# Second layer norm shared between ScalarE and VectorE ahead of the 32×32 block transposes, with the FFN weights re-laid for the resulting contraction order

A Trainium2 kernel in raw Bass, reviewed for correctness before it was run.

## The reference

~~~python
import numpy as np
import jax
import jax.numpy as jnp
def _softmax(x, axis=-1):
    return jax.nn.softmax(x, axis=axis)
def _gelu(x):
    return jax.nn.gelu(x, approximate=True)
def _silu(x):
    return jax.nn.silu(x)
def _sigmoid(x):
    return jax.nn.sigmoid(x)
def _layernorm(x, axis=-1, eps=1e-05):
    m = jnp.mean(x, axis=axis, keepdims=True)
    v = jnp.var(x, axis=axis, keepdims=True)
    return (x - m) / jnp.sqrt(v + eps)
def _scatter_add(tgt, idx, src, axis=0):
    return tgt.at[idx].add(src)
def _segment_sum(src, seg, n):
    return jax.ops.segment_sum(src, seg, n)
kernel_name = 'mk_xattn_ffn_d1_seqx_r2_228e2e'
def setup_inputs(seed: int=0):
    np.random.seed(seed)
    _w = jnp.asarray
    def _rec_inputs():
        import jax
        import jax.numpy as jnp
        _rk = jax.random.key(seed)
        x = -0.000125 + 0.9999 * jax.random.normal(jax.random.fold_in(_rk, 1), (8, 1024, 1024), jnp.float32)
        _lenS = 1024 - jax.random.randint(jax.random.fold_in(_rk, 7), (8,), 0, max(1, 1024 // 4) + 1, jnp.int32)
        _lenS2 = 64 - jax.random.randint(jax.random.fold_in(_rk, 8), (8,), 0, max(1, 64 // 4) + 1, jnp.int32)
        _ctx_2048P = jax.random.normal(jax.random.fold_in(_rk, 11), (8, 16, 1024), jnp.float32)
        _ctx_2048c = jax.random.dirichlet(jax.random.fold_in(_rk, 511), 0.3 * jnp.ones((16,), jnp.float32), (8, 64))
        _ctx_2048t = jnp.einsum('bsk,bkd->bsd', _ctx_2048c, _ctx_2048P)
        _ctx_2048t = _ctx_2048t * jax.lax.rsqrt(jnp.mean(jnp.square(_ctx_2048t)) + 1e-12) * 0.953939
        ctx_2048 = -0.000514642 + 1.00011 * (_ctx_2048t + 0.3 * jax.random.normal(jax.random.fold_in(_rk, 611), (8, 64, 1024), jnp.float32))
        _validS = jnp.arange(1024)[None, :] < _lenS[:, None]
        _validS2 = jnp.arange(64)[None, :] < _lenS2[:, None]
        _causal = jnp.tril(jnp.ones((1024, 1024), dtype=bool))
        mask_BxS2_bk0 = jnp.logical_not(jnp.broadcast_to(_validS2[:, :], (8, 64)))
        return (x, ctx_2048, mask_BxS2_bk0)
    x, ctx_2048, mask_BxS2_bk0 = _rec_inputs()
    def _L0_xattn_setup():
        import jax, jax.numpy as jnp
        import numpy as np
        key = jax.random.key(seed)
        k1, k2, k3 = jax.random.split(key, 3)
        B, S, D, M = (8, 1024, 1024, 128)
        hidden_states = jax.random.normal(k1, (B, S, D), dtype=jnp.float32)
        memory_tokens = jax.random.normal(k2, (B, M, D), dtype=jnp.float32)
        memory_mask = jax.random.randint(k3, (B, M), 0, 2).astype(jnp.bool_)
        return {'hidden_states': hidden_states, 'memory_tokens': memory_tokens, 'memory_mask': memory_mask}
    _L0_xattn_all = _L0_xattn_setup()
    _L0_xattn_in = {k: v for k, v in _L0_xattn_all.items() if k in ()}
    del _L0_xattn_all
    def _L0_ffn_setup():
        import jax, jax.numpy as jnp
        import numpy as np
        NUM_EXPERTS = 8
        RANK = 16
        TOP_K = 2
        SCALING = 32.0 / RANK
        IN_F = 1024
        OUT_F = 1024
        key = jax.random.key(seed)
        k1, k2, k3, k4, k5 = jax.random.split(key, 5)
        B, T = (4, 1024)
        x = jax.random.normal(k1, (B, T, IN_F), dtype=jnp.float32)
        bound_w = 1.0 / np.sqrt(IN_F)
        weight = jax.random.uniform(k2, (OUT_F, IN_F), jnp.float32, -bound_w, bound_w)
        lora_A = jax.random.uniform(k3, (NUM_EXPERTS, RANK, IN_F), jnp.float32, -bound_w, bound_w)
        lora_B = 0.02 * jax.random.normal(k4, (NUM_EXPERTS, OUT_F, RANK), dtype=jnp.float32)
        router_w = jax.random.uniform(k5, (NUM_EXPERTS, IN_F), jnp.float32, -bound_w, bound_w)
        return {'x': x, 'weight': weight, 'lora_A': lora_A, 'lora_B': lora_B, 'router_w': router_w}
    _L0_ffn_all = _L0_ffn_setup()
    _L0_ffn_in = {k: v for k, v in _L0_ffn_all.items() if k in ('weight', 'lora_A', 'lora_B', 'router_w')}
    del _L0_ffn_all
    return {'x': x, 'ctx_2048': ctx_2048, 'mask_BxS2_bk0': mask_BxS2_bk0, 'L0_ffn_weight': _L0_ffn_in['weight'], 'L0_ffn_lora_A': _L0_ffn_in['lora_A'], 'L0_ffn_lora_B': _L0_ffn_in['lora_B'], 'L0_ffn_router_w': _L0_ffn_in['router_w']}
def reference(x, ctx_2048, mask_BxS2_bk0, L0_ffn_weight, L0_ffn_lora_A, L0_ffn_lora_B, L0_ffn_router_w):
    import jax
    import jax.numpy as jnp
    def _L0_xattn_ref(hidden_states, memory_tokens, memory_mask):
        import jax, jax.numpy as jnp
        import numpy as np
        B, S, D = hidden_states.shape
        scale = 1.0 / jnp.sqrt(jnp.asarray(D, hidden_states.dtype))
        scores = jnp.einsum('bsd,bmd->bsm', hidden_states, memory_tokens) * scale
        neg_inf = jnp.asarray(-1e+30, scores.dtype)
        scores = jnp.where(memory_mask[:, None, :], scores, neg_inf)
        attn = jax.nn.softmax(scores, axis=-1)
        readout = jnp.einsum('bsm,bmd->bsd', attn, memory_tokens)
        valid_b = jnp.any(memory_mask, axis=-1)
        out = jnp.where(valid_b[:, None, None], readout, jnp.zeros_like(readout))
        return out
    def _L0_ffn_ref(x, weight, lora_A, lora_B, router_w):
        import jax, jax.numpy as jnp
        import numpy as np
        NUM_EXPERTS = 8
        RANK = 16
        TOP_K = 2
        SCALING = 32.0 / RANK
        IN_F = 1024
        OUT_F = 1024
        B, T, D = x.shape
        N = B * T
        base = jnp.einsum('btd,od->bto', x, weight)
        logits = jnp.einsum('btd,ed->bte', x, router_w)
        probs = jax.nn.softmax(logits, axis=-1)
        topk_vals, topk_idx = jax.lax.top_k(probs, TOP_K)
        topk_vals = topk_vals / topk_vals.sum(axis=-1, keepdims=True)
        w_dense = jnp.zeros((N, NUM_EXPERTS), dtype=x.dtype).at[jnp.arange(N)[:, None], topk_idx.reshape(N, TOP_K)].set(topk_vals.reshape(N, TOP_K))
        x_flat = x.reshape(N, D)
        Ax = jnp.einsum('nd,erd->ner', x_flat, lora_A)
        expert_out = jnp.einsum('ner,ne,eor->no', Ax, w_dense, lora_B) * SCALING
        return base + expert_out.reshape(B, T, OUT_F)
    x = x + _L0_xattn_ref(_layernorm(x, axis=-1), ctx_2048, mask_BxS2_bk0)
    x = x + _L0_ffn_ref(_layernorm(x, axis=-1), L0_ffn_weight, L0_ffn_lora_A, L0_ffn_lora_B, L0_ffn_router_w)
    return x
_drawn_inputs = setup_inputs
def setup_inputs(seed=0):
    import zlib
    import numpy as np
    out = dict(_drawn_inputs(seed))
    spreads = {}
    factors = {}
    for name, (base, spread) in spreads.items():
        noise = np.random.default_rng([zlib.crc32(name.encode()), seed]).standard_normal(out[name].shape)
        drawn = base * np.exp(spread * noise) if base else spread * noise
        out[name] = jnp.asarray(drawn.astype(out[name].dtype))
    for name, factor in factors.items():
        out[name] = (out[name] * factor).astype(out[name].dtype)
    return out
~~~

## The kernel before

This version gave wrong values:

~~~text
output 0 (8, 1024, 1024): relative error 5.966e-01 (under 2e-2 is asked for); farthest at (0, 54, 54): -0.7243840098381042 for 16.288236618041992
~~~

~~~python
import concourse.bass as bass
from concourse import mybir
from contextlib import ExitStack
def xattn_lora_moe_kernel(
    nc: bass.Bass,
    x_in: bass.AP,
    xT_in: bass.AP,
    ctx_in: bass.AP,
    mask_in: bass.AP,
    wT_in: bass.AP,
    bT_in: bass.AP,
    out: bass.AP,
):
    f32 = mybir.dt.float32
    f32r = mybir.dt.float32r
    u8 = mybir.dt.uint8
    u32 = mybir.dt.uint32
    ALU = mybir.AluOpType
    ACT = mybir.ActivationFunctionType
    AX = mybir.AxisListType
    P = 128
    NT, _, D = x_in.shape
    NB, M, _ = ctx_in.shape
    ER, O = bT_in.shape
    WC = wT_in.shape[2]
    LR = WC - O
    E = LR - ER
    R = ER // E
    C = D // P
    HC = C // 2
    H = 512
    TPB = NT // NB
    T2 = 2 * P
    XS = 4
    Q = 4
    QP = P // Q
    EPS = 1e-5
    SCALING = 2.0
    SCALE = float(D) ** -0.5
    MASKED = 1e30
    assert D == 2 * H and O == 2 * H and M * 2 == P and ER == P and TPB % XS == 0
    SIDE = WC // 6 * 2
    W0 = O - 2 * SIDE
    GROUPS = [(0, W0 + LR), (W0 + LR, SIDE), (W0 + LR + SIDE, SIDE)]
    OUTS = [(0, W0), (W0, SIDE), (W0 + SIDE, SIDE)]
    G = len(GROUPS)
    WPARTS = 4
    CP = C // WPARTS
    def count(tile, per, more=0):
        b, j = tile
        return b * (TPB * per) + (j * per + more)
    def after(tile, n):
        return (tile[0], tile[1] + n)
    def exists(tile):
        return not isinstance(tile[0], int) or tile[0] * TPB + tile[1] < NT
    def slot(tile):
        return tile[1] % XS
    def pairs(tile, per, more=0):
        b, j = tile
        return b * (TPB // 2 * per) + (j // 2 * per + more)
    stack = ExitStack()
    with stack:
        def sb(name, shape, dt=f32):
            return stack.enter_context(nc.sbuf_tensor(name, shape, dt))
        def ps(name, shape):
            return stack.enter_context(nc.psum_tensor(name, shape, f32))
        def sem(name):
            return stack.enter_context(nc.semaphore(name))
        w_hi = sb("w_hi", [P, C, WC], f32r)
        w_lo = sb("w_lo", [P, C, WC], f32r)
        b_hi = sb("b_hi", [P, O], f32r)
        b_lo = sb("b_lo", [P, O], f32r)
        w_raw = [sb(f"w_raw{i}", [P, C, GROUPS[0][1]]) for i in range(2)]
        b_raw = sb("b_raw", [P, O])
        ctxT = sb("ctxT", [P, C, 2 * M], f32r)
        ctx_hi = sb("ctx_hi", [P, D], f32r)
        ctx_lo = sb("ctx_lo", [P, D], f32r)
        ctx_raw = sb("ctx_raw", [P, D])
        ctx_centred = sb("ctx_centred", [P, D])
        ctx_stats = sb("ctx_stats", [P, 12])
        ctx_mean_var = sb("ctx_mean_var", [P, 2])
        mask_raw = sb("mask_raw", [P, M], u8)
        mask_f = sb("mask_f", [P, M])
        mask_bias = sb("mask_bias", [P, M])
        any_valid = sb("any_valid", [P, 1])
        x = sb("x", [P, XS, D])
        xn2 = sb("xn2", [P, Q, D // Q])
        xT_raw = sb("xT_raw", [P, 2, C, T2])
        xT_hi = sb("xT_hi", [P, C, T2], f32r)
        xT_lo = sb("xT_lo", [P, C, T2], f32r)
        sT = sb("sT", [P, T2])
        x2T = sb("x2T", [P, C, P])
        xT2_hi = sb("xT2_hi", [P, 2, C, P], f32r)
        xT2_lo = sb("xT2_lo", [P, 2, C, P], f32r)
        ident = sb("ident", [P, P])
        iota8 = sb("iota8", [P, E])
        neg_half = sb("neg_half", [P, 1])
        stats1 = sb("stats1", [P, 12])
        mean_var1 = sb("mean_var1", [P, 2])
        var_eps1 = sb("var_eps1", [P, 1])
        rstd1 = sb("rstd1", [P, 1])
        stats2 = sb("stats2", [P, 12])
        mean_var2 = sb("mean_var2", [P, 2])
        var_eps2 = sb("var_eps2", [P, 1])
        rstd2 = sb("rstd2", [P, 1])
        neg_mean2 = sb("neg_mean2", [P, 1])
        shift2 = sb("shift2", [P, 1])
        s_part = sb("s_part", [P, M])
        s_all = sb("s_all", [P, M])
        neg_max = sb("neg_max", [P, 1])
        e_all = sb("e_all", [P, M])
        e_split = sb("e_split", [P, 2 * M], f32r)
        e_sum = sb("e_sum", [P, 1])
        e_inv = sb("e_inv", [P, 1])
        e_scale = sb("e_scale", [P, 1])
        eT = sb("eT", [P, P], f32r)
        top8 = sb("top8", [P, 8])
        top8_at = sb("top8_at", [P, 8], u32)
        top2_at = sb("top2_at", [P, 2])
        gate_num = sb("gate_num", [P, 2])
        gate_den = sb("gate_den", [P, 1])
        gate_inv = sb("gate_inv", [P, 1])
        gate = sb("gate", [P, 2])
        gate_a = sb("gate_a", [P, E])
        gate_b = sb("gate_b", [P, E])
        w_dense = sb("w_dense", [P, E])
        h = sb("h", [P, ER])
        hT_hi = sb("hT_hi", [P, P], f32r)
        hT_lo = sb("hT_lo", [P, P], f32r)
        base_ps = [[ps(f"base_ps{g}_{k}", [P, H]) for k in range(2 if g == 0 else 1)] for g in range(G)]
        s_ps = ps("s_ps", [P, H])
        h_ps = ps("h_ps", [P, H])
        ro_ps = ps("ro_ps", [P, D])
        st_ps = ro_ps[:, 0:2 * M]
        et_ps = ro_ps[:, H:H + P]
        def base_bank(tile, g):
            return base_ps[g][tile[1] % len(base_ps[g])]
        def lr_ps(tile):
            return base_bank(tile, 0)[:, W0:W0 + LR]
        def half(t, i):
            return t[:, i * H:(i + 1) * H]
        def chunks(t, i):
            return t[:, i * HC:(i + 1) * HC, :].rearrange("p c n -> p (c n)")
        def both_rows(t, i):
            return half(t, i).rearrange("p (c k m) -> p c k m", c=HC, k=2)[:, :, 0, :]
        def c_half(t, i):
            return t[:, i * HC:(i + 1) * HC, :]
        def w_columns(t, g):
            c0, n = GROUPS[g]
            return t[:, :, c0:c0 + n]
        def w_part(t, g, r):
            return w_columns(t, g)[:, r * CP:(r + 1) * CP, :]
        def raw_part(g, r):
            return w_raw[g % 2][:, r * CP:(r + 1) * CP, 0:GROUPS[g][1]]
        x_loaded = [sem(f"x_loaded{s}") for s in range(XS)]
        stored = [sem(f"stored{s}") for s in range(XS)]
        xT_loaded = [sem(f"xT_loaded{i}") for i in range(2)]
        ctx_loaded = [sem(f"ctx_loaded{i}") for i in range(3)]
        w_loaded = [sem(f"w_loaded{g}") for g in range(G)]
        b_loaded = sem("b_loaded")
        constants_ready = sem("constants_ready")
        ident_zeroed = sem("ident_zeroed")
        waits_alone = sem("waits_alone")
        w_hi_done = [sem(f"w_hi_done{g}") for g in range(G)]
        w_split = [sem(f"w_split{g}") for g in range(G)]
        b_hi_done = sem("b_hi_done")
        b_split = sem("b_split")
        ctx_step = sem("ctx_step")
        ctxT_done = sem("ctxT_done")
        ctxT_hi_done = sem("ctxT_hi_done")
        ctxT_split = sem("ctxT_split")
        ctx_hi_done = sem("ctx_hi_done")
        ctx_split = sem("ctx_split")
        mask_step = sem("mask_step")
        ln1_step = sem("ln1_step")
        rstd1_done = sem("rstd1_done")
        xT_hi_done = sem("xT_hi_done")
        xT_split = sem("xT_split")
        sT_done = sem("sT_done")
        sT_copied = sem("sT_copied")
        scores_done = sem("scores_done")
        softmax_step = sem("softmax_step")
        exp_done = sem("exp_done")
        e_split_done = sem("e_split_done")
        eT_done = sem("eT_done")
        eT_copied = sem("eT_copied")
        readout_done = sem("readout_done")
        x1_done = sem("x1_done")
        ln2_step = sem("ln2_step")
        rstd2_done = sem("rstd2_done")
        neg_mean2_done = sem("neg_mean2_done")
        shift2_done = sem("shift2_done")
        xn2_done = sem("xn2_done")
        x2T_done = sem("x2T_done")
        x2T_hi_done = sem("x2T_hi_done")
        x2T_split = sem("x2T_split")
        lr_done = sem("lr_done")
        router_step = sem("router_step")
        gate_exp_done = sem("gate_exp_done")
        h_done = sem("h_done")
        hT_done = sem("hT_done")
        hT_hi_done = sem("hT_hi_done")
        hT_split = sem("hT_split")
        base_done = sem("base_done")
        FREE = 2 * G
        out_done = sem("out_done")
        block = stack.enter_context(nc.Block())
        def w_low(engine, g, r):
            engine.wait_ge(w_hi_done[g], r + 1)
            engine.tensor_tensor(w_part(w_lo, g, r), raw_part(g, r), w_part(w_hi, g, r).bitcast(f32),
                                 ALU.subtract).then_inc(w_split[g], 1)
        @block.sync
        def _(sp):
            def load_x(tile):
                b, j = tile
                sp.dma_start(x[:, slot(tile), :], x_in[b * TPB + j]).then_inc(x_loaded[slot(tile)], 16)
            def load_xT(tile):
                b, j = tile
                k = j // 2 % 2
                sp.dma_start(xT_raw[:, k], xT_in[b * (TPB // 2) + j // 2]).then_inc(xT_loaded[k], 16)
            def load_ctx(b):
                sp.dma_start(ctx_raw[0:M, :], ctx_in[b]).then_inc(ctx_loaded[0], 16)
                sp.dma_start(ctx_raw[M:P, :], ctx_in[b]).then_inc(ctx_loaded[1], 16)
                sp.dma_start(mask_raw[:, :], mask_in[b].partition_broadcast(P)).then_inc(ctx_loaded[2], 16)
            def load_w(g):
                c0, n = GROUPS[g]
                sp.dma_start(w_raw[g % 2][:, :, 0:n], wT_in[:, :, c0:c0 + n]).then_inc(w_loaded[g], 16)
            load_ctx(0)
            load_xT((0, 0))
            load_x((0, 0))
            load_w(0)
            load_w(1)
            load_x((0, 1))
            load_xT((0, 2))
            sp.wait_ge(w_split[0], WPARTS)
            load_w(2)
            load_x((0, 2))
            sp.dma_start(b_raw[:, :], bT_in).then_inc(b_loaded, 16)
            load_x((0, 3))
            def step(tile):
                b, j = tile
                if j % 2 == 0 and exists(after(tile, 4)):
                    sp.wait_ge(xT_split, pairs(tile, 2, 2))
                    load_xT(after(tile, 4))
                sp.wait_ge(out_done, count(tile, G, FREE + G))
                sp.dma_start(out[b * TPB + j], x[:, slot(tile), :]).then_inc(stored[slot(tile)], 16)
                if exists(after(tile, XS)):
                    sp.wait_ge(stored[slot(tile)], b * (16 * TPB // XS) + 16 * (j // XS + 1))
                    load_x(after(tile, XS))
                if j == 0 and exists((b, TPB)):
                    sp.wait_ge(ctx_split, b + 1)
                    sp.wait_ge(mask_step, b * 3 + 3)
                    load_ctx(b + 1)
            with sp.Fori(0, NB - 1) as b:
                for j in range(TPB):
                    step((b, j))
            for j in range(TPB):
                step((NB - 1, j))
            for s in range(XS):
                sp.wait_ge(stored[s], 16 * NT // XS)
        @block.gpsimd
        def _(pool):
            pool.memset(ident[:, :], 0.0).then_inc(ident_zeroed, 1)
            pool.wait_ge(ident_zeroed, 1)
            pool.affine_select(out=ident[:, :], in_=ident[:, :], compare_op=ALU.not_equal, fill=1.0,
                               base=0, pattern=[[-1, P]], channel_multiplier=1).then_inc(constants_ready, 1)
            for e in range(E):
                pool.memset(iota8[:, e:e + 1], float(e)).then_inc(constants_ready, 1)
            pool.memset(gate_num[:, 0:1], 1.0).then_inc(constants_ready, 1)
            pool.memset(neg_half[:, :], -0.5).then_inc(constants_ready, 1)
            pool.wait_ge(constants_ready, E + 3)
            def rstd(tile, var_eps, out_, steps, done):
                pool.wait_ge(steps, count(tile, 4, 4))
                pool.tensor_tensor(out_[:, :], var_eps[:, :], neg_half[:, :], ALU.pow).then_inc(done, 1)
            def norm1(tile):
                rstd(tile, var_eps1, rstd1, ln1_step, rstd1_done)
            def norm2(tile):
                rstd(tile, var_eps2, rstd2, ln2_step, rstd2_done)
                pool.wait_ge(neg_mean2_done, count(tile, 1, 1))
                pool.wait_ge(rstd2_done, count(tile, 1, 1))
                pool.tensor_tensor(shift2[:, :], neg_mean2[:, :], rstd2[:, :], ALU.mult).then_inc(shift2_done, 1)
            def step(tile):
                if exists(after(tile, 2)):
                    norm1(after(tile, 2))
                if exists(after(tile, 1)):
                    norm2(after(tile, 1))
            norm1((0, 0))
            norm2((0, 0))
            norm1((0, 1))
            for r in range(WPARTS):
                w_low(pool, G - 1, r)
            with pool.Fori(0, NB - 1) as b:
                for j in range(TPB):
                    step((b, j))
            for j in range(TPB):
                step((NB - 1, j))
        @block.scalar
        def _(act):
            def ctxT_high(b):
                for i in range(2):
                    act.wait_ge(ctxT_done, b * 2 + i + 1)
                    act.copy(ctxT[:, i * HC:(i + 1) * HC, 0:M], both_rows(ro_ps, i)).then_inc(ctxT_hi_done, 1)
            def ctx_high(b):
                act.wait_ge(ctx_loaded[0], b * 16 + 16)
                act.wait_ge(ctx_loaded[1], b * 16 + 16)
                act.wait_ge(readout_done, count((b, 0), 2))
                act.copy(ctx_hi[:, :], ctx_raw[:, :]).then_inc(ctx_hi_done, 1)
            def xT_high(tile, i):
                b, j = tile
                k = j // 2 % 2
                act.wait_ge(xT_loaded[k], b * (16 * TPB // 4) + 16 * (j // 4 + 1))
                act.wait_ge(sT_done, pairs(tile, 1))
                act.copy(c_half(xT_hi, i), c_half(xT_raw[:, k], i)).then_inc(xT_hi_done, 1)
            def sT_copy(tile):
                act.wait_ge(sT_done, pairs(tile, 1, 1))
                act.wait_ge(scores_done, count(tile, 1))
                act.copy(sT[:, :], s_ps[:, 0:T2]).then_inc(sT_copied, 1)
            def softmax_exp(tile):
                act.wait_ge(softmax_step, count(tile, 5, 3))
                act.wait_ge(e_split_done, count(tile, 1))
                act.wait_ge(x1_done, count(tile, 2))
                act.wait_ge(eT_done, count(tile, 1))
                act.activation(e_all[:, :], s_all[:, :], ACT.Exp, bias=neg_max[:, :],
                               accum_out=e_sum[:, :]).then_inc(exp_done, 1)
                act.activation(e_split[:, 0:M], s_all[:, :], ACT.Exp, bias=neg_max[:, :]).then_inc(exp_done, 1)
            def eT_copy(tile):
                act.wait_ge(eT_done, count(tile, 1, 1))
                act.wait_ge(readout_done, count(tile, 2))
                act.copy(eT[:, :], et_ps).then_inc(eT_copied, 1)
            def norm2(tile, g):
                rows = slice(g * QP, (g + 1) * QP)
                if g == 0:
                    act.wait_ge(shift2_done, count(tile, 1, 1))
                for a in range(Q):
                    act.activation(xn2[a * QP:(a + 1) * QP, g, :], x[rows, slot(tile), a * (D // Q):(a + 1) * (D // Q)],
                                   ACT.Identity, bias=shift2[rows, :], scale=rstd2[rows, :]).then_inc(xn2_done, 1)
            def x2T_high(tile):
                act.wait_ge(x2T_done, count(tile, Q, Q))
                for i in range(2):
                    act.copy(chunks(xT2_hi[:, tile[1] % 2], i), chunks(x2T, i)).then_inc(x2T_hi_done, 1)
            def gate_exp(tile):
                act.wait_ge(router_step, count(tile, 9, 1))
                act.activation(gate_num[:, 1:2], top8[:, 0:1], ACT.Exp, bias=top8[:, 1:2],
                               scale=-1.0).then_inc(gate_exp_done, 1)
            def hT_high(tile):
                act.wait_ge(hT_done, count(tile, 1, 1))
                act.copy(hT_hi[:, :], h_ps[:, 0:P]).then_inc(hT_hi_done, 1)
            def w_high(g, r):
                act.wait_ge(w_loaded[g], 16)
                act.copy(w_part(w_hi, g, r), raw_part(g, r)).then_inc(w_hi_done[g], 1)
            def step(tile):
                b, j = tile
                nxt, nxt2 = after(tile, 1), after(tile, 2)
                if exists(after(tile, 2 + j % 2)):
                    xT_high(after(tile, 2 + j % 2), 1 - j % 2)
                if exists(nxt):
                    eT_copy(nxt)
                gate_exp(tile)
                if j == TPB - 3 and exists((b, TPB)):
                    ctxT_high(b + 1)
                if exists(nxt):
                    for g in range(Q):
                        norm2(nxt, g)
                        if g == Q - 2 and j % 2 == 0 and exists(nxt2):
                            sT_copy(nxt2)
                        if g == Q - 2:
                            hT_high(tile)
                    x2T_high(nxt)
                else:
                    hT_high(tile)
                if exists(nxt2):
                    softmax_exp(nxt2)
                if j == TPB - 2 and exists((b, TPB)):
                    ctx_high(b + 1)
            act.wait_ge(constants_ready, E + 3)
            ctx_high(0)
            xT_high((0, 0), 0)
            ctxT_high(0)
            xT_high((0, 0), 1)
            w_high(0, 0)
            w_high(0, 1)
            sT_copy((0, 0))
            w_high(0, 2)
            softmax_exp((0, 0))
            w_high(0, 3)
            eT_copy((0, 0))
            for r in range(WPARTS):
                w_high(1, r)
            for g in range(Q):
                norm2((0, 0), g)
            x2T_high((0, 0))
            softmax_exp((0, 1))
            xT_high((0, 2), 0)
            for r in range(WPARTS):
                w_high(2, r)
            act.wait_ge(b_loaded, 16)
            act.copy(b_hi[:, :], b_raw[:, :]).then_inc(b_hi_done, 1)
            with act.Fori(0, NB - 1) as b:
                for j in range(TPB):
                    step((b, j))
            for j in range(TPB):
                step((NB - 1, j))
        @block.vector
        def _(dve):
            def mask(b):
                dve.wait_ge(ctx_loaded[2], b * 16 + 16)
                dve.tensor_copy(mask_f[:, :], mask_raw[:, :]).then_inc(mask_step, 1)
                dve.wait_ge(mask_step, b * 3 + 1)
                dve.tensor_scalar(mask_bias[:, :], mask_f[:, :], -1.0, MASKED, ALU.add, ALU.mult)\
                   .then_inc(mask_step, 1)
                dve.reduce_max(any_valid[:, :], mask_f[:, :], AX.X).then_inc(mask_step, 1)
            def ctx_centre(b):
                dve.wait_ge(ctx_loaded[0], b * 16 + 16)
                dve.wait_ge(ctx_loaded[1], b * 16 + 16)
                for i in range(2):
                    dve.bn_stats(ctx_stats[:, 6 * i:6 * i + 6], half(ctx_raw, i)).then_inc(ctx_step, 1)
                dve.wait_ge(ctx_step, b * 4 + 2)
                dve.sem_inc(waits_alone, 1)
                dve.bn_aggr(ctx_mean_var[:, :], ctx_stats[:, :]).then_inc(ctx_step, 1)
                dve.wait_ge(ctx_step, b * 4 + 3)
                dve.tensor_scalar(ctx_centred[:, :], ctx_raw[:, :], ctx_mean_var[:, 0:1], None, ALU.subtract)\
                   .then_inc(ctx_step, 1)
            def ctxT_low(b):
                for i in range(2):
                    c = slice(i * HC, (i + 1) * HC)
                    dve.wait_ge(ctxT_hi_done, b * 2 + i + 1)
                    dve.tensor_tensor(ctxT[:, c, M:2 * M], both_rows(ro_ps, i), ctxT[:, c, 0:M].bitcast(f32),
                                      ALU.subtract).then_inc(ctxT_split, 1)
            def ctx_low(b):
                dve.wait_ge(ctx_hi_done, b + 1)
                dve.tensor_tensor(ctx_lo[:, :], ctx_raw[:, :], ctx_hi[:, :].bitcast(f32),
                                  ALU.subtract).then_inc(ctx_split, 1)
            def norm_stats(tile, stats, mean_var, var_eps, steps, times):
                for i in range(2):
                    dve.bn_stats(stats[:, 6 * i:6 * i + 6], half(x[:, slot(tile), :], i)).then_inc(steps, 1)
                dve.wait_ge(steps, count(tile, 4, 2))
                dve.sem_inc(waits_alone, 1)
                dve.bn_aggr(mean_var[:, :], stats[:, :]).then_inc(steps, 1)
                dve.wait_ge(steps, count(tile, 4, 3))
                dve.tensor_scalar(var_eps[:, :], mean_var[:, 1:2], EPS, times, ALU.add, ALU.mult).then_inc(steps, 1)
            def norm1_stats(tile):
                b, j = tile
                dve.wait_ge(x_loaded[slot(tile)], b * (16 * TPB // XS) + 16 * (j // XS + 1))
                norm_stats(tile, stats1, mean_var1, var_eps1, ln1_step, SCALE ** -2)
            def xT_low(tile, i):
                dve.wait_ge(xT_hi_done, pairs(tile, 2, i + 1))
                dve.tensor_tensor(c_half(xT_lo, i), c_half(xT_raw[:, tile[1] // 2 % 2], i),
                                  c_half(xT_hi, i).bitcast(f32), ALU.subtract).then_inc(xT_split, 1)
            def softmax_scores(tile):
                b, j = tile
                if j % TPB == 0:
                    dve.wait_ge(mask_step, b * 3 + (j // TPB * 3 + 3))
                dve.wait_ge(rstd1_done, count(tile, 1, 1))
                dve.wait_ge(scores_done, count(tile, 1, 1))
                dve.scalar_tensor_tensor(out=s_part[:, :], in0=st_ps[:, M:2 * M], scalar=rstd1[:, :],
                                         in1=mask_bias[:, :], op0=ALU.mult, op1=ALU.add).then_inc(softmax_step, 1)
                dve.wait_ge(softmax_step, count(tile, 5, 1))
                dve.scalar_tensor_tensor(out=s_all[:, :], in0=st_ps[:, 0:M], scalar=rstd1[:, :],
                                         in1=s_part[:, :], op0=ALU.mult, op1=ALU.add).then_inc(softmax_step, 1)
                dve.wait_ge(softmax_step, count(tile, 5, 2))
                dve.tensor_reduce(out=neg_max[:, :], in_=s_all[:, :], axis=AX.X, op=ALU.max,
                                  negate=True).then_inc(softmax_step, 1)
            def softmax_split(tile):
                dve.wait_ge(exp_done, count(tile, 2, 2))
                dve.tensor_tensor(e_split[:, M:2 * M], e_all[:, :], e_split[:, 0:M].bitcast(f32),
                                  ALU.subtract).then_inc(e_split_done, 1)
                dve.reciprocal(e_inv[:, :], e_sum[:, :]).then_inc(softmax_step, 1)
                dve.wait_ge(softmax_step, count(tile, 5, 4))
                dve.tensor_tensor(e_scale[:, :], e_inv[:, :], any_valid[:, :], ALU.mult).then_inc(softmax_step, 1)
            def add_readout(tile):
                dve.wait_ge(softmax_step, count(tile, 5, 5))
                for i in range(2):
                    xh = half(x[:, slot(tile), :], i)
                    dve.wait_ge(readout_done, count(tile, 2, i + 1))
                    dve.scalar_tensor_tensor(out=xh, in0=half(ro_ps, i), scalar=e_scale[:, :], in1=xh,
                                             op0=ALU.mult, op1=ALU.add).then_inc(x1_done, 1)
            def norm2_stats(tile):
                dve.wait_ge(x1_done, count(tile, 2, 2))
                norm_stats(tile, stats2, mean_var2, var_eps2, ln2_step, 1.0)
                dve.tensor_scalar(neg_mean2[:, :], mean_var2[:, 0:1], -1.0, None, ALU.mult).then_inc(neg_mean2_done, 1)
            def x2_transposes(tile):
                for g in range(Q):
                    dve.wait_ge(xn2_done, count(tile, Q * Q, Q * (g + 1)))
                    dve.transpose(x2T[:, :, g * QP:(g + 1) * QP], xn2[:, g, :].rearrange("p (c n) -> p c n", n=QP))\
                       .then_inc(x2T_done, 1)
            def x2T_low(tile):
                k = tile[1] % 2
                for i in range(2):
                    dve.wait_ge(x2T_hi_done, count(tile, 2, i + 1))
                    dve.tensor_tensor(chunks(xT2_lo[:, k], i), chunks(x2T, i), chunks(xT2_hi[:, k], i).bitcast(f32),
                                      ALU.subtract).then_inc(x2T_split, 1)
            def router_top(tile):
                logits = lr_ps(tile)[:, ER:LR]
                dve.wait_ge(lr_done, count(tile, 1, 1))
                dve.sem_inc(waits_alone, 1)
                dve.max(top8[:, :], logits).then_inc(router_step, 1)
                dve.wait_ge(router_step, count(tile, 9, 1))
                dve.sem_inc(waits_alone, 1)
                dve.max_index(top8_at[:, :], top8[:, :], logits).then_inc(router_step, 1)
                dve.wait_ge(router_step, count(tile, 9, 2))
                dve.tensor_copy(top2_at[:, :], top8_at[:, 0:2]).then_inc(router_step, 1)
            def router_gate(tile):
                dve.wait_ge(gate_exp_done, count(tile, 1, 1))
                dve.tensor_scalar_add(gate_den[:, :], gate_num[:, 1:2], 1.0).then_inc(router_step, 1)
                dve.wait_ge(router_step, count(tile, 9, 4))
                dve.reciprocal(gate_inv[:, :], gate_den[:, :]).then_inc(router_step, 1)
                dve.wait_ge(router_step, count(tile, 9, 5))
                dve.tensor_scalar(gate[:, :], gate_num[:, :], gate_inv[:, :], SCALING, ALU.mult, ALU.mult)\
                   .then_inc(router_step, 1)
                dve.wait_ge(router_step, count(tile, 9, 6))
                dve.tensor_scalar(gate_a[:, :], iota8[:, :], top2_at[:, 0:1], gate[:, 0:1], ALU.is_equal, ALU.mult)\
                   .then_inc(router_step, 1)
                dve.tensor_scalar(gate_b[:, :], iota8[:, :], top2_at[:, 1:2], gate[:, 1:2], ALU.is_equal, ALU.mult)\
                   .then_inc(router_step, 1)
                dve.wait_ge(router_step, count(tile, 9, 8))
                dve.tensor_tensor(w_dense[:, :], gate_a[:, :], gate_b[:, :], ALU.add).then_inc(router_step, 1)
                dve.wait_ge(router_step, count(tile, 9, 9))
                dve.tensor_tensor(h[:, :].rearrange("p (e r) -> p e r", r=R),
                                  lr_ps(tile)[:, 0:ER].rearrange("p (e r) -> p e r", r=R),
                                  w_dense[:, :].unsqueeze(2).to_broadcast([P, E, R]),
                                  ALU.mult).then_inc(h_done, 1)
            def hT_low(tile):
                dve.wait_ge(hT_hi_done, count(tile, 1, 1))
                dve.tensor_tensor(hT_lo[:, :], h_ps[:, 0:P], hT_hi[:, :].bitcast(f32),
                                  ALU.subtract).then_inc(hT_split, 1)
            def add_base(tile, g):
                o0, n = OUTS[g]
                xg = x[:, slot(tile), o0:o0 + n]
                dve.wait_ge(base_done, count(tile, G, g + 1))
                dve.tensor_tensor(xg, base_bank(tile, g)[:, 0:n], xg, ALU.add).then_inc(out_done, 1)
            def step(tile):
                b, j = tile
                nxt, nxt2 = after(tile, 1), after(tile, 2)
                if exists(nxt):
                    softmax_split(nxt)
                if exists(nxt2):
                    norm1_stats(nxt2)
                if exists(after(tile, 2 + j % 2)):
                    xT_low(after(tile, 2 + j % 2), 1 - j % 2)
                router_top(tile)
                if exists(nxt):
                    add_readout(nxt)
                    norm2_stats(nxt)
                router_gate(tile)
                if j == TPB - 4 and exists((b, TPB)):
                    ctx_centre(b + 1)
                if j == TPB - 3 and exists((b, TPB)):
                    ctxT_low(b + 1)
                if exists(nxt):
                    x2_transposes(nxt)
                hT_low(tile)
                if j == TPB - 2 and exists((b, TPB)):
                    mask(b + 1)
                if exists(nxt2):
                    softmax_scores(nxt2)
                if exists(nxt):
                    x2T_low(nxt)
                for g in range(G):
                    if g == G - 1 and j == TPB - 2 and exists((b, TPB)):
                        ctx_low(b + 1)
                    add_base(tile, g)
            dve.sem_inc(out_done, FREE)
            dve.wait_ge(constants_ready, E + 3)
            ctx_centre(0)
            xT_low((0, 0), 0)
            ctxT_low(0)
            xT_low((0, 0), 1)
            ctx_low(0)
            mask(0)
            norm1_stats((0, 0))
            w_low(dve, 0, 0)
            softmax_scores((0, 0))
            w_low(dve, 0, 1)
            softmax_split((0, 0))
            w_low(dve, 0, 2)
            w_low(dve, 0, 3)
            add_readout((0, 0))
            norm2_stats((0, 0))
            norm1_stats((0, 1))
            w_low(dve, 1, 0)
            x2_transposes((0, 0))
            softmax_scores((0, 1))
            x2T_low((0, 0))
            xT_low((0, 2), 0)
            for r in range(1, WPARTS):
                w_low(dve, 1, r)
            dve.wait_ge(b_hi_done, 1)
            dve.tensor_tensor(b_lo[:, :], b_raw[:, :], b_hi[:, :].bitcast(f32), ALU.subtract).then_inc(b_split, 1)
            with dve.Fori(0, NB - 1) as b:
                for j in range(TPB):
                    step((b, j))
            for j in range(TPB):
                step((NB - 1, j))
        @block.tensor
        def _(pe):
            def three(out_, a_hi, a_lo, w_h, w_l, start, stop, again=False):
                pe.matmul(out_, a_hi, w_h, start=start, stop=False, skip_group_check=again)
                pe.matmul(out_, a_hi, w_l, start=False, stop=False, skip_group_check=again)
                return pe.matmul(out_, a_lo, w_h, start=False, stop=stop, skip_group_check=again)
            def transposes(ps_, src, done):
                for c in range(C):
                    mm = pe.transpose(ps_[:, c * P:(c + 1) * P], src[:, c * P:(c + 1) * P], ident[:, :])
                    if c % HC == HC - 1:
                        mm.then_inc(done, 1)
            def ctx_transposes(b):
                pe.wait_ge(ctx_step, b * 4 + 4)
                transposes(ro_ps, ctx_centred, ctxT_done)
            def pair_scores(tile):
                b, j = tile
                if j % TPB == 0:
                    pe.wait_ge(ctxT_split, b * 2 + (j // TPB * 2 + 2))
                pe.wait_ge(xT_split, pairs(tile, 2, 2))
                for c in range(C):
                    pe.matmul(s_ps[:, 0:T2], ctxT[:, c, :], xT_hi[:, c, :], start=(c == 0), stop=False)
                    mm = pe.matmul(s_ps[:, 0:T2], ctxT[:, c, :], xT_lo[:, c, :], start=False, stop=(c == C - 1))
                mm.then_inc(sT_done, 1)
            def scores(tile):
                k = tile[1] % 2
                pe.wait_ge(sT_copied, pairs(tile, 1, 1))
                pe.wait_ge(x1_done, count(tile, 2))
                pe.transpose(st_ps, sT[:, k * P:(k + 1) * P], ident[:, :]).then_inc(scores_done, 1)
            def e_transpose(tile):
                pe.wait_ge(e_split_done, count(tile, 1, 1))
                pe.transpose(et_ps, e_split[:, :].bitcast(f32), ident[:, :]).then_inc(eT_done, 1)
            def readout(tile):
                b, j = tile
                if j % TPB == 0:
                    pe.wait_ge(ctx_split, b + j // TPB + 1)
                pe.wait_ge(eT_copied, count(tile, 1, 1))
                for i in range(2):
                    pe.matmul(half(ro_ps, i), eT[:, :], half(ctx_hi, i), start=True, stop=False)
                    pe.matmul(half(ro_ps, i), eT[:, :], half(ctx_lo, i), start=False, stop=True)\
                      .then_inc(readout_done, 1)
            def base(tile, g, chunks_):
                k = tile[1] % 2
                ps_ = base_bank(tile, g)[:, 0:GROUPS[g][1]]
                if chunks_[0] == 0:
                    if tile[1] == 0:
                        pe.wait_ge(w_split[g], WPARTS)
                    pe.wait_ge(out_done, count(tile, G, FREE - len(base_ps[g]) * G + g + 1))
                for c in chunks_:
                    if g == 0 and c % HC == 0:
                        pe.wait_ge(x2T_split, count(tile, 2, c // HC + 1))
                    mm = three(ps_, xT2_hi[:, k, c, :], xT2_lo[:, k, c, :], w_columns(w_hi, g)[:, c, :],
                               w_columns(w_lo, g)[:, c, :], c == 0, g == 0 and c == C - 1)
                if g == 0 and c == C - 1:
                    mm.then_inc(lr_done, 1)
            def h_transpose(tile):
                pe.wait_ge(h_done, count(tile, 1, 1))
                pe.transpose(h_ps[:, 0:P], h[:, :], ident[:, :]).then_inc(hT_done, 1)
            def lora_second(tile, g):
                o0, n = OUTS[g]
                if tile[1] == 0:
                    pe.wait_ge(b_split, 1)
                pe.wait_ge(hT_split, count(tile, 1, 1))
                three(base_bank(tile, g)[:, 0:n], hT_hi[:, :], hT_lo[:, :], b_hi[:, o0:o0 + n], b_lo[:, o0:o0 + n],
                      False, True, again=(g == 0)).then_inc(base_done, 1)
            def step(tile):
                b, j = tile
                nxt, nxt2 = after(tile, 1), after(tile, 2)
                base(tile, 0, range(HC))
                if exists(nxt):
                    e_transpose(nxt)
                base(tile, 0, range(HC, C))
                if exists(nxt):
                    readout(nxt)
                base(tile, 1, range(C))
                if j == TPB - 3 and exists((b, TPB)):
                    pe.wait_ge(x1_done, count(nxt, 2, 2))
                    ctx_transposes(b + 1)
                if j % 2 == 0 and exists(nxt2):
                    pair_scores(nxt2)
                base(tile, 2, range(3))
                h_transpose(tile)
                base(tile, 2, range(3, 6))
                if exists(nxt2):
                    if j == TPB - 3 and exists((b, TPB)):
                        pe.wait_ge(ctxT_split, b * 2 + 4)
                    scores(nxt2)
                base(tile, 2, range(6, C))
                for g in range(G):
                    lora_second(tile, g)
            pe.wait_ge(constants_ready, E + 3)
            ctx_transposes(0)
            pair_scores((0, 0))
            scores((0, 0))
            e_transpose((0, 0))
            readout((0, 0))
            scores((0, 1))
            with pe.Fori(0, NB - 1) as b:
                for j in range(TPB):
                    step((b, j))
            for j in range(TPB):
                step((NB - 1, j))
def kernel(x, ctx_2048, mask_BxS2_bk0, L0_ffn_weight, L0_ffn_lora_A, L0_ffn_lora_B, L0_ffn_router_w):
    import numpy as np
    import concourse.bacc as bacc
    from concourse import mybir as mb
    from concourse.bass_utils import run_bass_kernel_spmd
    P = 128
    def by_contraction(a):
        n, d = a.shape
        return np.ascontiguousarray(a.T.reshape(d // P, P, n).transpose(1, 0, 2))
    x, ctx, mask = np.asarray(x), np.asarray(ctx_2048), np.asarray(mask_BxS2_bk0)
    weight, lora_a, lora_b, router = (
        np.asarray(a) for a in (L0_ffn_weight, L0_ffn_lora_A, L0_ffn_lora_B, L0_ffn_router_w))
    B, S, D = x.shape
    E, R, _ = lora_a.shape
    O = weight.shape[0]
    w0 = O - 2 * ((O + E * R + E) // 6 * 2)
    arrays = {
        "x": np.ascontiguousarray(x.reshape(B * S // P, P, D)),
        "xT": np.stack([by_contraction(rows) for rows in x.reshape(B * S // (2 * P), 2 * P, D)]),
        "ctx": np.ascontiguousarray(ctx),
        "mask": np.ascontiguousarray(mask),
        "wT": by_contraction(np.concatenate([weight[:w0], lora_a.reshape(E * R, D), router, weight[w0:]])),
        "bT": np.ascontiguousarray(lora_b.transpose(0, 2, 1).reshape(E * R, O)),
    }
    nc = bacc.Bacc("TRN2", target_bir_lowering=False, num_devices=1)
    args = [nc.dram_tensor(f"in_{n}", a.shape, mb.dt.from_np(a.dtype), kind="ExternalInput").ap()
            for n, a in arrays.items()]
    out = nc.dram_tensor("out", (B * S // P, P, O), mb.dt.float32, kind="ExternalOutput").ap()
    xattn_lora_moe_kernel(nc, *args, out)
    r = run_bass_kernel_spmd(nc, [{f"in_{n}": a for n, a in arrays.items()}], core_ids=[0])
    return r.results[0]["out"].reshape(B, S, O)
~~~

## The change

The normalised rows for the FFN are written quadrant by quadrant into `xn2`, so that VectorE's 32×32 block transposes yield the transposed operand without the TensorE. This version divides that normalisation: VectorE makes column quarters 0 and 1 as `(x - mean) * rstd`, and ScalarE makes quarters 2 and 3 as `x * rstd + shift`, each with its own semaphore. The host lays the weights out with `by_quadrants`, so that partition and chunk of the weights name the same feature as the transposed activations.

~~~diff
--- before.py
+++ after.py
@@ -33,8 +33,11 @@
     T2 = 2 * P
     XS = 4
     Q = 4
     QP = P // Q
+    DQ = D // Q
+    DVE_Q = 2
+    ACT_Q = Q - DVE_Q
     EPS = 1e-5
     SCALING = 2.0
     SCALE = float(D) ** -0.5
     MASKED = 1e30
@@ -189,9 +192,10 @@
         ln2_step = sem("ln2_step")
         rstd2_done = sem("rstd2_done")
         neg_mean2_done = sem("neg_mean2_done")
         shift2_done = sem("shift2_done")
-        xn2_done = sem("xn2_done")
+        xn2_act_done = sem("xn2_act_done")
+        xn2_dve_done = sem("xn2_dve_done")
         x2T_done = sem("x2T_done")
         x2T_hi_done = sem("x2T_hi_done")
         x2T_split = sem("x2T_split")
         lr_done = sem("lr_done")
@@ -330,11 +334,11 @@
             def norm2(tile, g):
                 rows = slice(g * QP, (g + 1) * QP)
                 if g == 0:
                     act.wait_ge(shift2_done, count(tile, 1, 1))
-                for a in range(Q):
-                    act.activation(xn2[a * QP:(a + 1) * QP, g, :], x[rows, slot(tile), a * (D // Q):(a + 1) * (D // Q)],
-                                   ACT.Identity, bias=shift2[rows, :], scale=rstd2[rows, :]).then_inc(xn2_done, 1)
+                for a in range(DVE_Q, Q):
+                    act.activation(xn2[a * QP:(a + 1) * QP, g, :], x[rows, slot(tile), a * DQ:(a + 1) * DQ],
+                                   ACT.Identity, bias=shift2[rows, :], scale=rstd2[rows, :]).then_inc(xn2_act_done, 1)
             def x2T_high(tile):
                 act.wait_ge(x2T_done, count(tile, Q, Q))
                 for i in range(2):
                     act.copy(chunks(xT2_hi[:, tile[1] % 2], i), chunks(x2T, i)).then_inc(x2T_hi_done, 1)
@@ -477,11 +481,20 @@
             def norm2_stats(tile):
                 dve.wait_ge(x1_done, count(tile, 2, 2))
                 norm_stats(tile, stats2, mean_var2, var_eps2, ln2_step, 1.0)
                 dve.tensor_scalar(neg_mean2[:, :], mean_var2[:, 0:1], -1.0, None, ALU.mult).then_inc(neg_mean2_done, 1)
+            def norm2(tile):
+                dve.wait_ge(rstd2_done, count(tile, 1, 1))
+                for g in range(Q):
+                    rows = slice(g * QP, (g + 1) * QP)
+                    for a in range(DVE_Q):
+                        dve.tensor_scalar(xn2[a * QP:(a + 1) * QP, g, :], x[rows, slot(tile), a * DQ:(a + 1) * DQ],
+                                          mean_var2[rows, 0:1], rstd2[rows, :], ALU.subtract, ALU.mult)\
+                           .then_inc(xn2_dve_done, 1)
             def x2_transposes(tile):
                 for g in range(Q):
-                    dve.wait_ge(xn2_done, count(tile, Q * Q, Q * (g + 1)))
+                    dve.wait_ge(xn2_dve_done, count(tile, Q * DVE_Q, DVE_Q * (g + 1)))
+                    dve.wait_ge(xn2_act_done, count(tile, Q * ACT_Q, ACT_Q * (g + 1)))
                     dve.transpose(x2T[:, :, g * QP:(g + 1) * QP], xn2[:, g, :].rearrange("p (c n) -> p c n", n=QP))\
                        .then_inc(x2T_done, 1)
             def x2T_low(tile):
                 k = tile[1] % 2
@@ -546,8 +559,9 @@
                     ctx_centre(b + 1)
                 if j == TPB - 3 and exists((b, TPB)):
                     ctxT_low(b + 1)
                 if exists(nxt):
+                    norm2(nxt)
                     x2_transposes(nxt)
                 hT_low(tile)
                 if j == TPB - 2 and exists((b, TPB)):
                     mask(b + 1)
@@ -577,8 +591,9 @@
             add_readout((0, 0))
             norm2_stats((0, 0))
             norm1_stats((0, 1))
             w_low(dve, 1, 0)
+            norm2((0, 0))
             x2_transposes((0, 0))
             softmax_scores((0, 1))
             x2T_low((0, 0))
             xT_low((0, 2), 0)
@@ -700,8 +715,11 @@
     P = 128
     def by_contraction(a):
         n, d = a.shape
         return np.ascontiguousarray(a.T.reshape(d // P, P, n).transpose(1, 0, 2))
+    def by_quadrants(a):
+        n, d = a.shape
+        return np.ascontiguousarray(a.T.reshape(4, d // P, P // 4, n).transpose(0, 2, 1, 3).reshape(P, d // P, n))
     x, ctx, mask = np.asarray(x), np.asarray(ctx_2048), np.asarray(mask_BxS2_bk0)
     weight, lora_a, lora_b, router = (
         np.asarray(a) for a in (L0_ffn_weight, L0_ffn_lora_A, L0_ffn_lora_B, L0_ffn_router_w))
     B, S, D = x.shape
@@ -712,9 +730,9 @@
         "x": np.ascontiguousarray(x.reshape(B * S // P, P, D)),
         "xT": np.stack([by_contraction(rows) for rows in x.reshape(B * S // (2 * P), 2 * P, D)]),
         "ctx": np.ascontiguousarray(ctx),
         "mask": np.ascontiguousarray(mask),
-        "wT": by_contraction(np.concatenate([weight[:w0], lora_a.reshape(E * R, D), router, weight[w0:]])),
+        "wT": by_quadrants(np.concatenate([weight[:w0], lora_a.reshape(E * R, D), router, weight[w0:]])),
         "bT": np.ascontiguousarray(lora_b.transpose(0, 2, 1).reshape(E * R, O)),
     }
     nc = bacc.Bacc("TRN2", target_bir_lowering=False, num_devices=1)
     args = [nc.dram_tensor(f"in_{n}", a.shape, mb.dt.from_np(a.dtype), kind="ExternalInput").ap()
~~~

## The check

The check is the build for the chip, then a run in the instruction-level simulator with its race detector on. The run must end, and the outputs must be finite and agree with the reference within bounds. The ways it can end:

A. it passes
B. a data race: two accesses to the same memory (SBUF, PSUM or DRAM) that nothing orders, a PSUM bank conflict among them
C. a semaphore race: a wait that different increments can meet, or an increment or clear that is not ordered with a wait and can change what the wait sees
D. deadlock or hang: instructions wait on each other for ever, whether the build finds the cycle, the simulator stops, or the run times out
E. NaN or inf turns up in an output or on the way
F. wrong values: finite, but they differ from the reference by more than the check allows
G. a read of memory that was never written or still holds another tile's data, or an access out of bounds
H. the build refuses the kernel: no space, an operand or instruction that the hardware rules do not allow, or a check of the builder such as low-precision accumulation
I. the chip stops the program with an error

## The review, before the run

**Layout, the earlier fault.** `xn2[a*32+r, g, n]` holds row `g*32+r`, feature `a*256+n`. VectorE transposes each 32×32 block where it stands (the Trainium skill, "VectorE: DVE Perf Modes"). So `x2T[a*32+k, c, g*32+r]` is feature `a*256 + c*32 + k`.

`by_quadrants` reshapes `a.T` to (4, 8, 32, n) and transposes (0, 2, 1, 3). Partition `q*32+k`, chunk `c` is therefore feature `q*256 + c*32 + k`, an exact match. The old `by_contraction` gave `c*128+p`, a permuted contraction.

That accounts for the old message. A base of wrong order has error about sqrt(2)·0.58 against an output rms near 1.4, which is about 0.6. The expected 16.29 on batch 0's diagonal fits a weight row aligned with its x row (bound about 32·0.577 = 18.5), and a permutation destroys that alignment. `xT` and `ctxT` both keep `c*128+p`, so the scores stay consistent. `bT` contracts over expert and rank and is untouched.

**`xn2` write to read.** VectorE writes partitions 0–63 and ScalarE writes 64–127, so the writers are disjoint. The transpose waits for `count(tile, Q * DVE_Q, DVE_Q * (g + 1))` and `count(tile, Q * ACT_Q, ACT_Q * (g + 1))`. Each engine adds 2 per `g`, with `g` outermost, and 8 per tile. The thresholds are 8t+2, 8t+4, 8t+6 and 8t+8. Each semaphore has one in-order incrementer. The last activation of each group is still a=3 on ScalarE, so every ordering edge that ran through the old `xn2_done` survives.

**`xn2` reuse.** ScalarE waits in `x2T_high` for all four `x2T_done`. VectorE waits for `x2T_hi_done` in `x2T_low` before the next step. Both follow the old transposes, so neither overwrites live data.

**`rstd2`, `mean_var2`, `shift2`.** The new VectorE reader waits `rstd2_done` at t+1. `mean_var2` was already awaited through `ln2_step` 4t+3. The next `bn_aggr` comes after VectorE has waited for all eight `xn2_dve_done`. GpSimd rewrites `rstd2` only after `ln2_step` reaches 4(t+2). VectorE raises that after waiting for both engines' `xn2` counts. `shift2` and `neg_mean2` are covered by the `xn2_act_done` wait.

**`x`.** `norm2` reads after `x1_done` 2t+2. `add_base` rewrites the slot one step later, behind both `xn2` waits.

**Deadlock.** VectorE's new wait depends on GpSimd, which needs `ln1_step` of tile+2 and `ln2_step` of tile+1. Both are raised earlier in the same VectorE step. ScalarE's g=3 waits for `hT_done`, which needs `router_gate`, also earlier on VectorE. In the prologue GpSimd reaches `norm2((0, 0))` before its `w_low` work. The last tile skips `norm2` through `exists(nxt)`. No new cycle appears.

**Operand rules.** This is the place that deserves the least trust. `tensor_scalar` reads partitions from `g*32` and writes from `a*32`. The tensor and both pointer scalars share the `g*32` start and are all fp32. There is only one tensor input, so the hang condition for two SBUF inputs in different quadrants cannot arise. The refusal over differing input starts does not list `tensor_scalar` (same skill page). Each access covers 32 partitions at a multiple of 32. The ScalarE form already crossed quadrants this way in a completed run, and the two-pointer-scalar form is used for `gate_a`.

**Space and shapes.** One semaphore is added and no buffer. `wT` keeps shape (128, 8, 1160), with groups of 388, 386 and 386.

**Numerics.** `(x-mean)*rstd` and `x*rstd - mean*rstd` agree to fp32 rounding. The hi/lo splits are unchanged.

**PSUM.** No PSUM access is added, and the ordering of the existing ones is unchanged.

Chances: A 0.89, B 0.03, C 0.01, D 0.015, E 0.005, F 0.03, G 0.005, H 0.01, I 0.005.

Forecast: A

## The result

The version passed the check.

## Why

**Contraction order.** Three lines have to agree. ScalarE and VectorE place row `g*32+r`, feature `a*256+n` at `xn2[a*32+r, g, n]`. The block transpose writes `x2T[:, :, g * QP:(g + 1) * QP]`, so partition `a*32+k`, chunk `c` holds feature `a*256 + c*32 + k`. The host's `reshape(4, d // P, P // 4, n).transpose(0, 2, 1, 3)` puts feature `q*256 + c*32 + k` at partition `q*32+k`, chunk `c`. The two formulas are the same.

The version before has the same activation layout but builds `wT` with `by_contraction`, which gives `c*128 + p`. Every matmul ran, and the sum was over mismatched feature pairs: `relative error 5.966e-01`. Permuted weights predict an error near that size. The change also divides the norm, but the quarters keep the same value and place up to rounding. The split therefore cannot account for the cure, though no run with `by_quadrants` alone is shown. Leaving out the `transpose(0, 2, 1, 3)` would misplace features again (not run). `xT` rightly keeps `by_contraction`, since `ctxT` is built in 128-feature chunks.

**Two writers of `xn2`.** VectorE's `a` runs over 0 and 1 and ScalarE's over 2 and 3, so they write partitions 0–63 and 64–127. For global tile number t, each engine adds 2 per `g` and 8 per tile. The transposes wait for 8t+2, 8t+4, 8t+6 and 8t+8 on both `xn2_dve_done` and `xn2_act_done`. One shared semaphore would have been a hazard: one engine running ahead could meet a threshold meant for both (not run). Keeping the old `Q * Q` count on either new semaphore would ask for 16 increments per tile where 8 come, and would hang (not run).

**Reuse of `xn2`.** Before ScalarE starts the next tile it waits in `x2T_high` with `act.wait_ge(x2T_done, count(tile, Q, Q))`. VectorE waits in `x2T_low` for `x2T_hi_done`, which ScalarE raises only after that wait. Both come after the old transposes.

**Per-row scalars.** VectorE's new read of `rstd2` is ordered by `dve.wait_ge(rstd2_done, count(tile, 1, 1))`. Without it nothing orders GpSimd's write before that read (not run). In the other direction, GpSimd rewrites `rstd2` only at `ln2_step` 4(t+2). VectorE raises that after its transposes have waited for all eight marks from each engine. The same wait keeps the next `bn_aggr` from overwriting `mean_var2` too early.

**Progress.** In VectorE's step, `norm1_stats(nxt2)` and `norm2_stats(nxt)` stand before `norm2(nxt)`. GpSimd's `norm1` and `norm2` wait on nothing else from another engine; in the first step they also stand behind its `w_low` work, which ScalarE's prologue copies serve. `router_gate(tile)` also stands before it, so `hT_high`, which ScalarE meets before its last group, can be served. Moving `norm2(nxt)` ahead of `norm2_stats(nxt)` would make VectorE wait for a value it has not yet let GpSimd compute (not run).

**Operands.** Each new `tensor_scalar` has one tensor input, and its pointer scalars start on the same rows. Where `a` differs from `g` the output is in another quadrant, and the build accepted that.

**Not settled.** The passing error is not printed, so the margin under the bound is unknown. Whether the division makes the kernel faster is not shown.

## On a chip

No chip run is shown. By the Trainium skill page "VectorE: DVE Perf Modes", the hang between Vector instructions needs an instruction with two SBUF tensor inputs starting in different quadrants, and the new `tensor_scalar` has only one tensor input, so this change adds no such case. How precisely the chip multiplies the f32r hi/lo parts rests on nothing shown.

## The review in hindsight

The forecast was right. The deciding step was writing the feature index of `x2T` as `a*256 + c*32 + k` and setting it against the index that `by_quadrants` produces. The review then explained the earlier failure with the same formula. A permuted base of rms 0.58 has an error of about sqrt(2)·0.58, which against an output rms near 1.4 gives about 0.6, beside the printed 5.966e-01. That tied the old failure to the contraction order, and the matching indices showed that the edit removes this fault.

The count of 2 per `g` and 8 per tile closed the semaphore split. Following the old `x2T_done` edge to both engines closed the reuse of `xn2`.

The place given least trust, input on partitions `g*32` and output on `a*32`, was treated soundly. The ScalarE form had crossed quadrants in the earlier run, which finished with finite values, and the listed refusals concern inputs that differ. That precedent covers ScalarE only, so for VectorE the acceptance was an inference until this run confirmed it. No real flaw stands out.

## What to carry to other kernels

When a full transpose is replaced by 32×32 block transposes, write out which feature each partition and chunk holds and derive the other matmul operand's layout from that formula. A contraction whose two operands are in different orders can run cleanly and still give wrong numbers. When one producer is divided between two engines, give each its own semaphore, recount the thresholds per group and per tile, and check that both engines are held back from reusing the buffer. Check as well that every per-row scalar the new engine reads has a wait before the read and an order before its next write.
